# A change to a kernel

A Trainium2 kernel in raw Bass. Each change is traced through the code before it is run; then its result is given, and at the end why.

## The inputs

From the reference program:

~~~python
kernel_name = 'mk_macaron_d1_jaxref_r8_043eac'
_drawn_inputs = setup_inputs
def setup_inputs(seed: int=0):
    np.random.seed(seed)
    _w = jnp.asarray
    def _L0_attn_setup():
        import jax, jax.numpy as jnp
        import numpy as np
        from jax import lax
        N_EMBD = 128
        N_HEAD = 16
        HEAD_DIM = N_EMBD // N_HEAD
        EPS = 1e-06
        B, T = (4, 256)
        def _feature_map(x):
            return jax.nn.elu(x) + 1.0
        key = jax.random.key(seed)
        ks = jax.random.split(key, 5)
        scale = 1.0 / np.sqrt(N_EMBD)
        return {'x': jax.random.normal(ks[0], (B, T, N_EMBD), jnp.float32), 'W_attn': jax.random.normal(ks[1], (N_EMBD, 3 * N_EMBD), jnp.float32) * scale, 'b_attn': jax.random.normal(ks[2], (3 * N_EMBD,), jnp.float32) * 0.01, 'W_proj': jax.random.normal(ks[3], (N_EMBD, N_EMBD), jnp.float32) * scale, 'b_proj': jax.random.normal(ks[4], (N_EMBD,), jnp.float32) * 0.01}
    _L0_attn_in = _L0_attn_setup()
    def _L0_ffn_setup():
        import jax, jax.numpy as jnp
        import numpy as np
        B, S = (4, 64)
        H = 128
        I = 352
        E = 8
        K = 2
        IS = 176
        key = jax.random.key(seed)
        ks = jax.random.split(key, 8)
        def init(k, shape, fan_in):
            return (jax.random.normal(k, shape, jnp.float32) / np.sqrt(fan_in)).astype(jnp.float32)
        return {'hidden_states': jax.random.normal(ks[0], (B, S, H), jnp.float32), 'gate_w': init(ks[1], (H, E), H), 'Wg': init(ks[2], (E, H, I), H), 'Wu': init(ks[3], (E, H, I), H), 'Wd': init(ks[4], (E, I, H), I), 'Sg': init(ks[5], (H, IS), H), 'Su': init(ks[6], (H, IS), H), 'Sd': init(ks[7], (IS, H), IS)}
    _L0_ffn_in = _L0_ffn_setup()
    _d = {'L0_attn_x': _L0_attn_in['x'], 'L0_attn_W_attn': _L0_attn_in['W_attn'], 'L0_attn_b_attn': _L0_attn_in['b_attn'], 'L0_attn_W_proj': _L0_attn_in['W_proj'], 'L0_attn_b_proj': _L0_attn_in['b_proj'], 'L0_ffn_gate_w': _L0_ffn_in['gate_w'], 'L0_ffn_Wg': _L0_ffn_in['Wg'], 'L0_ffn_Wu': _L0_ffn_in['Wu'], 'L0_ffn_Wd': _L0_ffn_in['Wd'], 'L0_ffn_Sg': _L0_ffn_in['Sg'], 'L0_ffn_Su': _L0_ffn_in['Su'], 'L0_ffn_Sd': _L0_ffn_in['Sd']}
    _x0 = _d['L0_attn_x']
    _d['L0_attn_x'] = jax.random.normal(jax.random.fold_in(jax.random.key(seed), 1), (32, 256, 128), dtype=_x0.dtype)
    del _x0
    return _d
def setup_inputs(seed=0):
    import zlib
    import numpy as np
    out = dict(_drawn_inputs(seed))
    spreads = {}
    factors = {'L0_attn_b_attn': 3.526, 'L0_attn_b_proj': 3.795}
    for name, (base, spread) in spreads.items():
        noise = np.random.default_rng([zlib.crc32(name.encode()), seed]).standard_normal(out[name].shape)
        drawn = base * np.exp(spread * noise) if base else spread * noise
        out[name] = jnp.asarray(drawn.astype(out[name].dtype))
    for name, factor in factors.items():
        out[name] = (out[name] * factor).astype(out[name].dtype)
    return out
~~~

## The kernel

This version passes the check below. Parts that the changes do not touch are left out, as marked.

~~~python
import math
from contextlib import ExitStack
import concourse.bass as bass
from concourse import mybir
F32, F16, I32, U32 = mybir.dt.float32, mybir.dt.float16, mybir.dt.int32, mybir.dt.uint32
ALU = mybir.AluOpType
ACT = mybir.ActivationFunctionType
AX = mybir.AxisListType
P = 128
D = 128
E = 8
K = 2
# ... lines 13 to 17 left out
NJ = 4
# ... lines 19 to 23 left out
NBLK = T * K // BLK + E
# ... lines 25 to 32 left out
NOTOK = float(1 << 20)
SX, SWT, SH, SY, SBIAS = 10, 8, 2, 4, 10
SF = SX + SWT
ONE_ROW = 32
EPS_LN, EPS_DEN = 1e-5, 1e-6
# ... lines 38 to 43 left out
def macaron(nc, x, w_attn, b_attn, w_proj, b_proj, gate_w, wg, wu, wd, sg, su, sd, out):
    ctx = ExitStack()
    with ctx:
        def sb(name, shape, dt=F32):
            return ctx.enter_context(nc.sbuf_tensor(name, shape, dt))
# ... lines 49 to 52 left out
        routed = nc.dram_tensor("routed_rows", (ROWS, WORDS), F32).ap()
        result = nc.dram_tensor("expert_results", (K * T, D), F32).ap()
        X = sb("X", [P, T // P * D])
        PR = sb("PR", [P, NG * NJ * K])
        WGU = sb("WGU", [P, 2, 2 * E * FP], F16)
        WG, WU = WGU[:, :, 0:E * FP], WGU[:, :, E * FP:2 * E * FP]
        WD = sb("WD", [P, 2, E * NC * D], F16)
        GW = sb("GW", [P, 2, E], F16)
        SGW = sb("SGW", [P, 2, FS], F16)
        SUW = sb("SUW", [P, 2, FS], F16)
        SDW = sb("SDW", [P, 2, SC * D], F16)
        AW = sb("AW", [P, 2, 3 * D], F16)
        PW = sb("PW", [P, 2, D], F16)
        WSIZE = E * NC * D
        space = sb("space", [P, 3 * WSIZE])
        expert_w = [space[:, w * WSIZE:(w + 1) * WSIZE] for w in range(3)]
        taken = [0]
        def reused(pattern, **sizes):
            n, at = 1, taken[0]
            for size in sizes.values():
                n *= size
            taken[0] += n
            return space[:, at:at + n].rearrange(pattern, **sizes)
        prod = sb("prod", [P, 2, KVW])
        small_w = prod[:, :, :].rearrange("p a w -> p (a w)")
        bias_f = sb("bias_f", [P, 4 * D])
        bias_l = sb("bias_l", [P, 4 * D], F16)
        bias = sb("bias", [P, 4 * D], F16)
        rows_a = sb("rows_a", [P, P], F16)
        rows_p = sb("rows_p", [P, P], F16)
        ident = sb("ident", [P, P], F16)
        ident32 = sb("ident32", [P, P])
        exp_shift = sb("exp_shift", [P, 1])
        before = sb("before", [P, P], F16)
        ones16 = sb("ones16", [P, P], F16)
        upto = sb("upto", [P, P])
        ones32 = sb("ones32", [P, P])
        expert_no = sb("expert_no", [P, NJ, E])
        block_no = sb("block_no", [P, NBLK])
        base = sb("base", [P, E])
        base_i = sb("base_i", [P, E], I32)
        region0 = sb("region0", [P, E])
        pad_rows = sb("pad_rows", [P, HALVES, WORDS])
        xn = sb("xn", [P, 2, NJ, D])
        stats = sb("stats", [P, 4, NJ, 6])
        mv = sb("mv", [P, 4, NJ, 2])
        var = sb("var", [P, 4, NJ])
        rstd = sb("rstd", [P, 4, NJ])
        shift = sb("shift", [P, 4, NJ])
        newton = sb("newton", [P, 4, NJ])
        row = [sb(f"row{v}", [P, NJ, WORDS]) for v in range(ROWS_AHEAD)]
        xT = [sb(f"xT{u}", [P, 2, GT], F16) for u in range(2)]
        lg = sb("lg", [P, NJ, E])
        top = sb("top", [P, NJ, E])
        which = sb("which", [P, NJ, E], U32)
# ... lines 108 to 114 stand in the diff
        ssil = sb("ssil", [SW, SC, GT])
        sh32 = sb("sh32", [SW, SC, GT])
        shT = sb("shT", [SW, 2, SC, GT], F16)
        nb = sb("nb", [P, E])
        nbi = sb("nbi", [P, E], I32)
        cum = sb("cum", [P, E])
        past = sb("past", [P, NBLK, E])
        eb = sb("eb", [P, NBLK])
        startb = sb("startb", [P, NBLK])
        rowf = sb("rowf", [P, NBLK])
        row_i = sb("row_i", [P, NBLK], I32)
        exp_i = sb("exp_i", [P, NBLK + 2], I32)
        xe = [sb(f"xe{v}", [P, HALVES, WORDS]) for v in range(XE)]
        eT = [sb(f"eT{u}", [P, 2, BLK], F16) for u in range(2)]
        esil = [sb(f"esil{u}", [P, NC * BLK]) for u in range(2)]
        eh32 = [sb(f"eh32{u}", [P, NC * BLK]) for u in range(2)]
        ehT = [sb(f"ehT{u}", [P, 2, NC, BLK], F16) for u in range(2)]
        ey = [sb(f"ey{u}", [P, HALVES, D]) for u in range(2)]
        places = sb("places", [P, NBLK * HALVES])
        eidx = [sb(f"eidx{u}", [P, HALVES], U32) for u in range(2)]
        carrier = sb("carrier", [P, 2])
        ticket = sb("ticket", [P, ROWS_AHEAD])
        Y = [reused("p (j k d) -> p j k d", j=NJ, k=K, d=D) for u in range(2)]
        YL = [space[:, u * K * GT:(u + 1) * K * GT].rearrange("p (j k d) -> p j k d", j=NJ, k=K) for u in range(LAST)]
        xa = sb("xa", [P, 2, NJ, D], F16)
        xaT = sb("xaT", [P, 2, GT], F16)
        expo = sb("expo", [P, 2, 2, 2 * D])
        qk = sb("qk", [P, 2, 2, 2 * D])
        val = sb("val", [P, 2, 2, HEADS, VD])
        kv = reused("p (q a w) -> p q a w", q=2, a=2, w=KVW)
        num = reused("p (j h v) -> p j h v", j=NJ, h=HEADS, v=VD)
        rden = sb("rden", [P, NJ, HEADS])
        y32 = reused("p (j d) -> p j d", j=NJ, d=D)
        yaT = sb("yaT", [P, 2, GT], F16)
        is_row = sb("is_row", [P, 2])
        ffn = [0]
        PSUM = ps("PSUM", [P, 8 * 512])
        def bank(n, m=1):
            return PSUM[:, 512 * n:512 * (n + m)]
        PT = bank(0).bitcast(F16)
        PL = bank(1)
        PG = [bank(2), bank(3)]
        PS = [[(bank(2), bank(4)), (bank(3), bank(5))], [(bank(2), bank(3)), (bank(2), bank(3))]]
        HIDDEN = [bank(4, 2)[0:SW, :].rearrange("p (c t) -> p c t", c=SC), sh32[:, :, :]]
        PQKV = bank(2, 2).rearrange("p (a c) -> p a c", a=2)
        PT32 = bank(0)
        PXN = bank(7).rearrange("p (j d) -> p j d", j=NJ)
        POS = [bank(6), bank(4)]
        KV0 = (3 * 512 - KVW) // 2
        PKV = bank(5, 3)[:, KV0:KV0 + KVW]
        PE_T = bank(7).bitcast(F16)
        PE_Y = bank(6)
        s_small_weights, s_first_tokens, s_tokens = sem("s_small_weights"), sem("s_first_tokens"), sem("s_tokens")
        s_filled, s_constants, s_weights_low, s_weights_high = sem("s_filled"), sem("s_constants"), sem("s_weights_low"), sem("s_weights_high")
# ... lines 169 to 187 left out
        s_combined, s_weighed, s_deviations = sem("s_combined"), sem("s_weighed"), sem("s_deviations")
# ... lines 189 to 191 left out
        s_y, s_y_high, s_y_turned, s_yaT, s_projected, s_attention_added = (
            sem("s_y"), sem("s_y_high"), sem("s_y_turned"), sem("s_yaT"), sem("s_projected"), sem("s_attention_added"))
        s_stored = sem("s_stored")
        def wait(eng, s, v):
            if not isinstance(v, int) or v > 0:
# ... lines 197 to 237 left out
        def weight_parts(w, b):
            if not isinstance(w, int) or w < 2:
# ... lines 240 to 242 left out
            v, e, q = expert_w[2].rearrange("p (e c h) -> p e c h", e=E, c=NC), slice(2 * b, 2 * b + 2), FI - 2 * P
# ... lines 244 to 251 left out
        def _(sp):
# ... lines 253 to 297 left out
            def results(g, h):
                return result[bass.ds(g * (GT * K) + h * (GT * K // 2), GT * K // 2), :].rearrange("(j p k) d -> p j k d", p=P, k=K)
# ... lines 300 to 330 left out
        def _(pool):
# ... lines 332 to 337 left out
            pool.memset(ident[:, :], 0.0)
# ... lines 339 to 348 left out
            pool.affine_select(out=ident[:, :], in_=ident[:, :], compare_op=ALU.not_equal, fill=1.0, base=0,
# ... lines 350 to 364 left out
            for v in range(ROWS_AHEAD):
                pool.iota(row[v][:, :, WORDS - 2], [[K * TILE, NJ]], base=(v if v < 2 else v - ROWS_AHEAD) * K * GT, channel_multiplier=K,
                          allow_small_or_imprecise_dtypes=True)
            pool.drain().then_inc(s_constants, 1)
            def scatter(n, u):
                pool.wait_ge(s_placed_rows, n + 1)
                pool.wait_ge(s_row_words, n + 1)
                pool.tensor_tensor(ticket[:, u:u + 1], ones32[:, 0:1], ones32[:, 0:1], ALU.mult).then_inc(s_ticket, 1)
                for k in range(K):
# ... lines 374 to 376 left out
            def results(n, u):
                pool.wait_ge(s_block_results, n + 1)
                pool.tensor_tensor(carrier[:, u:u + 1], ones32[:, 0:1], ones32[:, 0:1], ALU.mult).then_inc(s_carrier, 1)
                for h in range(HALVES):
                    pool.indirect_dma_start(result, bass.IndirectOffsetOnAxis(ap=eidx[u][:, h:h + 1], axis=0),
                                            ey[u][:, h, :], None, bounds_check=K * T - 1, oob_is_err=False
# ... lines 383 to 386 left out
            def outer(m, q, a):
                pool.wait_ge(s_features, m * 2 + (q + 1))
                k4 = qk[:, q, a, D:2 * D].rearrange("p (h j i) -> p h j i", h=HEADS, j=1).to_broadcast([P, HEADS, VD, HD])
                v4 = val[:, q, a, :, :].rearrange("p h (j i) -> p h j i", i=1).to_broadcast([P, HEADS, VD, HD])
                pool.tensor_tensor(kv[:, q, a, :].rearrange("p (h j i) -> p h j i", h=HEADS, j=VD), k4, v4, ALU.mult
                                   ).then_inc(s_outer, 1)
            def combine(g, u):
                pool.wait_ge(s_weighed, g - 1)
                for k in range(K):
                    pool.tensor_tensor(X3(g), X3(g), Y[u][:, :, k, :], ALU.add)
# ... lines 397 to 400 left out
            for f in range(2):
# ... lines 402 to 404 left out
                else:
                    def step(m, u, route, attend, ready, settle):
# ... lines 407 to 412 left out
                        if ready and not (isinstance(m, int) and m in (-2, NG - 3)):
# ... lines 414 to 424 left out
                for v in range(ROWS_AHEAD):
                    pool.wait_ge(s_scattered[v], 16 * K * NJ * (NG // ROWS_AHEAD + (NG // 2 if f and v < 2 else 0)))
# ... lines 427 to 432 left out
        def _(act):
            def part(dst, src):
                return act.activation(dst, src, ACT.Copy, scale=float(2 ** SWT))
            def expert_weights(w, b):
                if not isinstance(w, int):
# ... lines 438 to 444 left out
            def normalize(dst, slot, g):
                xs = X3(g)
                for j in range(NJ):
                    act.activation(dst[:, j, :], xs[:, j, :], ACT.Identity, scale=rstd[:, slot, j:j + 1],
                                   bias=shift[:, slot, j:j + 1])
                act.drain()
            def norm_first(g, v, known):
                act.wait_ge(s_deviations, known)
                wait(act, s_norm_low, g)
                normalize(PXN, v, g)
            def high_first(g, v):
                wait(act, s_scattered[v], (g - v) * (16 * K * NJ // ROWS_AHEAD))
                act.activation(row[v][:, :, 0:D // 2].bitcast(F16), PXN, ACT.Copy).then_inc(s_norm_high, 1)
            def norm(n, u, g):
                act.wait_ge(s_deviations, g + (NG + 3))
                normalize(xn[:, 0, :, :], 0, g)
            def high(n, u, g):
                act.wait_ge(s_scattered[u], (g - u) * (16 * K * NJ // 2) + 16 * K * NJ * NG // ROWS_AHEAD)
# ... lines 463 to 466 left out
            def shared_silu(n, c):
                act.wait_ge(s_shared_gates, n * UNITS + (c + 1))
                act.activation(ssil[:, c, :], PS[ffn[0]][c][0][0:SW, :], ACT.Silu,
                               scale=2.0 ** -(SX + SWT)).then_inc(s_shared_silu, 1)
# ... lines 471 to 474 left out
            def tanh(n):
                act.wait_ge(s_margin, n + 1)
                act.activation(th[:, :], margin[:, :], ACT.Tanh, scale=0.5 * 2.0 ** -(SX + SWT)).then_inc(s_tanh, 1)
            def words(n, v, g):
                tanh(n)
                act.activation(row[v][:, :, WORDS - 1], which[:, :, 0], ACT.Copy)
                if not isinstance(n, int) or n >= ROWS_AHEAD:
                    act.activation(row[v][:, :, WORDS - 2], row[v][:, :, WORDS - 2], ACT.Copy,
                                   bias=float((2 if ffn[0] else ROWS_AHEAD) * K * GT))
                act.drain()
                pr = PR[:, cols(g, NJ * K)].rearrange("p (j k) -> p j k", k=K)
                for k in range(K):
                    last = act.activation(pr[:, :, k], th[:, :], ACT.Copy, scale=0.5 - k, bias=0.5)
                last.then_inc(s_row_words, 1)
            def norm_high(m):
                act.wait_ge(s_deviations, m + (NG + 1))
# ... lines 491 to 502 left out
            def weigh(g, u):
                act.wait_ge(s_Y[u], (g - u) * (16 * K // 2) + 16 * K)
                for k in range(K):
                    for j in range(NJ):
                        last = act.activation(Y[u][:, j, k, :], Y[u][:, j, k, :], ACT.Copy,
                                              scale=PR[:, cols(g, NJ * K, j * K + k, 1)])
                last.then_inc(s_weighed, 1)
            def weigh_last(g, u):
                act.wait_ge(s_YL[u], (g - u) * (16 * K // LAST) + 16 * K)
                for j in range(NJ):
                    last = act.activation(YL[u][:, j, 1, :], YL[u][:, j, 1, :], ACT.Copy,
                                          scale=PR[:, cols(g, NJ * K, j * K + 1, 1)])
                last.then_inc(s_weighed, 1)
            def y_high(m):
                act.wait_ge(s_y_turned, m + 1)
                act.activation(yaT[:, 0, :], PT32[:, :], ACT.Copy, scale=float(2 ** SY)).then_inc(s_y_high, 1)
            def silu(n, u):
                act.wait_ge(s_block_products, n + 1)
                act.activation(esil[u][:, :], PSUM[:, 1536 * u:1536 * u + 768], ACT.Silu,
                               scale=2.0 ** -(SX + SWT)).then_inc(s_block_silu, 1)
# ... lines 523 to 552 left out
            def first_ffn(n, v, i=None, b=None):
                u = v % 2
                edge = isinstance(n, int)
# ... lines 556 to 571 left out
            def streams(m, u, route, attend, ready, settle):
# ... lines 573 to 575 left out
                if ready and not (isinstance(m, int) and m in (-2, NG - 3)):
# ... lines 577 to 602 left out
            for w, n in ((GW, E), (SGW, FS), (SUW, FS), (AW, 3 * D), (PW, D)):
# ... lines 604 to 626 left out
        def _(pe):
# ... lines 628 to 631 left out
            def transpose_group(src, s):
                for part in range(2):
                    for j in range(NJ):
                        mm = pe.transpose(PT[:, part * GT + j * P:part * GT + (j + 1) * P], src(part, j), ident[:, :])
# ... lines 636 to 645 left out
            def logits(n, u):
# ... lines 647 to 649 left out
                for j in range(NJ):
                    t = slice(j * P, (j + 1) * P)
# ... lines 652 to 654 left out
            def gate_up(n, u, c):
                gates, ups = PS[ffn[0]][c]
                w = slice(c * SW, (c + 1) * SW)
# ... lines 658 to 666 left out
            def positions(n):
                pe.wait_ge(s_chosen, n + 1)
                pos = PL[:, 64:64 + (NJ + 1) * E]
                ch = chosen[:, :, :].rearrange("p j e -> p (j e)")
                pe.matmul(pos[:, 0:NJ * E], before[:, :], ch, start=True, stop=False, skip_group_check=True)
                for d in range(1, NJ + 1):
                    mm = pe.matmul(pos[:, d * E:(NJ + 1) * E], ones16[:, :], ch[:, 0:(NJ + 1 - d) * E], start=False,
                                   stop=(d == NJ), skip_group_check=True)
                mm.then_inc(s_positions, 1)
            def down(n, m=None):
# ... lines 677 to 679 left out
                else:
                    pe.wait_ge(s_attention_added, m + 1)
                for j in range(NJ):
                    t = slice(j * P, (j + 1) * P)
                    for c in range(SC):
                        h = slice(c * D, (c + 1) * D)
                        mm = product(POS[ffn[0]][:, j * D:(j + 1) * D], [shT[:, 0, c, t], shT[:, 1, c, t]],
                                     [SDW[0:SW, 0, h], SDW[0:SW, 1, h]], start=(c == 0), stop=(c == SC - 1))
                mm.then_inc(s_shared_out, 1)
            def attention_transposes(m):
                pe.wait_ge(s_attn_low, m + 1)
                if not isinstance(m, int) or m > 1:
# ... lines 692 to 695 left out
            def qkv_products(m, q, a):
                j = 2 * q + a
                if q == 0:
                    pe.wait_ge(s_xaT, m + 1)
                    if not isinstance(m, int) or m > 2:
# ... lines 701 to 707 left out
                t = slice(j * P, (j + 1) * P)
                pe.matmul(PG[a][:, 0:3 * D], rows_a[:, :], bias[:, 0:3 * D], start=True, stop=False)
                product(PG[a][:, 0:3 * D], [xaT[:, 0, t], xaT[:, 1, t]], [AW[:, 0, :], AW[:, 1, :]], start=False
# ... lines 711 to 720 left out
            def y_transposes(m, route):
# ... lines 722 to 726 left out
                for j in range(NJ):
                    mm = pe.transpose(PT32[:, j * P:(j + 1) * P], y32[:, j, :], ident32[:, :])
                mm.then_inc(s_y_turned, 1)
            def project(m):
                pe.wait_ge(s_yaT, m + 1)
                if not isinstance(m, int) or m > 1:
                    pe.wait_ge(s_shared_added, m + (NG - 1))
                pe.matmul(POS[1], rows_p[:, :], bias[:, 3 * D:4 * D].rearrange("p (j d) -> p j d", j=1).to_broadcast([P, NJ, D]),
                          start=True, stop=False)
                for j in range(NJ):
                    t = slice(j * P, (j + 1) * P)
                    mm = product(POS[ffn[0]][:, j * D:(j + 1) * D], [yaT[:, 0, t], yaT[:, 1, t]], [PW[:, 0, :], PW[:, 1, :]],
                                 start=False, stop=(j == NJ - 1))
                mm.then_inc(s_projected, 1)
            def block_transposes(n, v):
                pe.wait_ge(s_block_rows[v], (n - v) * (16 // XE) + 16)
                wait(pe, s_block_T, n)
                for part in range(2):
                    for h in range(HALVES):
                        at = part * BLK + h * P
                        mm = pe.transpose(PE_T[:, at:at + P],
                                          xe[v][:, h, part * D // 2:(part + 1) * D // 2].bitcast(F16), ident[:, :])
                mm.then_inc(s_block_turned, 1)
            numbers = [pe.alloc_register(f"number{v}") for v in range(XE)]
            def read_number(m, v):
                pe.reg_load([numbers[v]], exp_i[0:1, bass.ds(m, 1)])
            def number(v):
                return pe.snap(numbers[v], min_val=0, max_val=E - 1)
            def block_gate_up(n, u, e, ahead=None, v=0):
                pe.wait_ge(s_block_T, n + 1)
                wait(pe, s_block_hidden, n - 1)
                for W, o in ((WG, 0), (WU, NC * BLK)):
                    if o and ahead is not None:
                        read_number(ahead, v)
                    for c in range(NC):
                        w = [W[:, a, bass.ds(e * FP + c * P, P)] for a in range(2)]
                        at = 1536 * u + o + c * BLK
                        mm = product(PSUM[:, at:at + BLK], w, [eT[u][:, 0, :], eT[u][:, 1, :]])
                mm.then_inc(s_block_products, 1)
            def block_down(n, u, e):
                pe.wait_ge(s_block_low, n + 1)
                wait(pe, s_block_results, n)
                for h in range(HALVES):
                    t = slice(h * P, (h + 1) * P)
                    for c in range(NC):
                        w = [WD[:, a, bass.ds(e * (NC * D) + c * D, D)] for a in range(2)]
                        mm = product(PE_Y[:, h * D:(h + 1) * D], [ehT[u][:, 0, c, t], ehT[u][:, 1, c, t]], w,
                                     start=(c == 0), stop=(c == NC - 1))
                mm.then_inc(s_block_out, 1)
            def experts(f):
                n0, n1 = f * NBLK, (f + 1) * NBLK
                PASS = 2 * XE
                def step(m, v, e, turn=True, down=True, read=True):
                    n, u, w = m + n0, v % 2, (v + 1) % XE
                    if turn:
                        block_transposes(n + 1, w)
                    block_gate_up(n, u, e[v], m + 1 if read else None, w)
                    if read:
                        e[w] = number(w)
                    if down:
                        block_down(n - 2, u, e[v - 2])
                read_number(0, 0)
                e = [number(0)] * XE
                block_transposes(n0, 0)
                step(0, 0, e, down=False)
                step(1, 1, e, down=False)
                with pe.Fori(0, (NBLK - 4) // PASS) as i:
                    e = [number(v) for v in range(XE)]
                    for b in range(PASS):
                        step(i * PASS + (2 + b), (2 + b) % XE, e)
                e = [number(v) for v in range(XE)]
                for m in range(2 + (NBLK - 4) // PASS * PASS, NBLK):
# ... lines 799 to 807 stand in the diff
                u = v % 2
                edge = isinstance(n, int)
                logits(n, u)
                if not edge or n < NG - 1:
                    transposes(n + 1, (v + 1) % 4)
                gate_up(n, u, 0)
                positions(n)
                gate_up(n, u, 1)
                if not edge or n > 0:
                    down(n - 1)
                if not edge or n < NG - 1:
                    pe.wait_ge(s_xT, n + 2)
                    keep_warm(4)
            def streams(m, u, route, attend, ready, settle):
                n = m + NG
                if settle:
                    last = isinstance(m, int) and m >= NG - 1
                    if last:
                        pe.wait_ge(s_shared_hidden, (n - 1) * UNITS)
                    else:
                        pe.wait_ge(s_qkv_parts, (m + 1) * 2 + 2)
                        pe.wait_ge(s_features, (m + 1) * 2 + 2)
# ... lines 830 to 836 stand in the diff
                    running_sums(m + 1, 1, 0)
                if ready:
                    attention_transposes(m + 2)
                    for a in range(2):
                        qkv_products(m + 2, 0, a)
                if attend:
                    running_sums(m + 1, 1, 1)
                if route:
                    transposes(n, u, m, ready)
                if ready:
                    for a in range(2):
                        qkv_products(m + 2, 1, a)
                if settle:
                    if isinstance(m, int) and m == NG:
                        pe.wait_ge(s_shared_added, n - 1)
                        down(n - 1, m - 1)
                    else:
                        down(n - 1, m)
                if route:
                    if settle:
                        pe.wait_ge(s_placed_rows, n)
                    logits(n, u)
                if attend:
                    y_transposes(m + 1, route)
                if ready:
                    running_sums(m + 2, 0, 0)
                if attend:
                    project(m + 1)
                if route:
                    positions(n)
            ffn[0] = 0
            transposes(0, 0)
            groups(pe, first_ffn)
            down(NG - 1)
            phase_end(pe, 1)
            experts(0)
            phase_end(pe, 2)
            ffn[0] = 1
            streams_of(pe, streams)
            phase_end(pe, 3)
            experts(1)
            phase_end(pe, 4)
        @block.vector
        def _(dve):
            def low(dst, src, high, scale):
                return dve.scalar_tensor_tensor(out=dst, in0=src, scalar=float(2 ** scale), in1=high,
                                                op0=ALU.mult, op1=ALU.subtract)
            def e3(ap, n):
                return ap.rearrange("p (e i) -> p e i", e=E)[:, :, 0:n]
            dve.memset(WGU[:, :, :].rearrange("p a (e i) -> p (a e) i", e=2 * E)[:, :, FI:FP], 0.0)
            for a in range(2):
                dve.memset(WD[FI - 2 * P:P, a, :].rearrange("p (e c h) -> p e c h", e=E, c=NC)[:, :, NC - 1, :], 0.0)
            dve.drain().then_inc(s_weights_low, 1)
            def expert_weights(w, b, done):
                dve.wait_ge(s_weights_high, done)
                for dst, src in weight_parts(w, b):
                    low(dst[1], src, dst[0], SWT)
            def moments(slot, g):
                xs = X3(g)
                for j in range(NJ):
                    dve.bn_stats(stats[:, slot, j, :], xs[:, j, :])
                dve.drain()
                for j in range(NJ):
                    dve.bn_aggr(mv[:, slot, j, :], stats[:, slot, j, :])
            def deviations(count, first=0, last=2):
                q = slice(first, last)
                v, y, a = var[:, q, :], rstd[:, q, :], newton[:, q, :]
                dve.drain()
                dve.tensor_scalar(v, mv[:, q, :, 1], EPS_LN, 2.0 ** (-2 * SX), ALU.add, ALU.mult)
                dve.drain()
                dve.tensor_scalar(y.bitcast(I32), v.bitcast(I32), -0.5, float(0x5f3759df), ALU.mult, ALU.add)
                dve.drain()
                for _ in range(3):
                    dve.tensor_tensor(a, y, y, ALU.mult)
                    dve.drain()
                    dve.scalar_tensor_tensor(out=a, in0=a, scalar=-0.5, in1=v, op0=ALU.mult, op1=ALU.mult)
                    dve.drain()
                    dve.scalar_tensor_tensor(out=y, in0=a, scalar=1.5, in1=y, op0=ALU.add, op1=ALU.mult)
# ... lines 915 to 920 stand in the diff
                dve.tensor_reduce(lg[:, :, :], PL[:, 0:NJ * 2 * E].rearrange("p (j b e) -> p j e b", j=NJ, b=2), AX.X, ALU.add)
                dve.drain()
                for j in range(NJ):
                    dve.max(top[:, j, :], lg[:, j, :])
                dve.drain()
                for j in range(NJ):
                    dve.max_index(which[:, j, :], top[:, j, :], lg[:, j, :])
                dve.tensor_tensor(margin[:, :], top[:, :, 0], top[:, :, 1], ALU.subtract).then_inc(s_margin, 1)
                dve.drain()
                dve.tensor_tensor(pick[:, :, :, :],
                                  expert_no[:, :, :].rearrange("p (k j) e -> p k j e", k=1).to_broadcast([P, K, NJ, E]),
                                  which[:, :, 0:K].rearrange("p j (k e) -> p k j e", e=1).to_broadcast([P, K, NJ, E]),
                                  ALU.is_equal)
                dve.drain()
                dve.tensor_tensor(chosen[:, :, :], pick[:, 0, :, :], pick[:, 1, :, :], ALU.add).then_inc(s_chosen, 1)
            def place(n, u, g):
# ... lines 937 to 946 stand in the diff
                dve.tensor_reduce(idx[u][:, :, :], pk[:, :, :, :], AX.X, ALU.max).then_inc(s_placed_rows, 1)
            def shared(n, c):
                dve.wait_ge(s_shared_silu, n * UNITS + (c + 1))
                dve.wait_ge(s_shared_ups, n * UNITS + (c + 1))
                dve.scalar_tensor_tensor(out=HIDDEN[ffn[0]][:, c, :], in0=PS[ffn[0]][c][1][0:SW, :], scalar=2.0 ** (SH - SX - SWT),
                                         in1=ssil[:, c, :], op0=ALU.mult, op1=ALU.mult).then_inc(s_shared_hidden, 1)
            def shared_low(n):
                dve.wait_ge(s_shared_high, n + 1)
                low(shT[:, 1, :, :], HIDDEN[ffn[0]], shT[:, 0, :, :], 0).then_inc(s_shared_low, 1)
            def shared_add(n, g):
                dve.wait_ge(s_shared_out, n + 1)
                xg = X[:, cols(g, GT)]
                dve.scalar_tensor_tensor(out=xg, in0=POS[ffn[0]], scalar=0.5 * 2.0 ** -(SH + SWT), in1=xg,
                                         op0=ALU.mult, op1=ALU.add).then_inc(s_shared_added, 1)
            def ends():
                dve.drain()
                dve.tensor_copy(base_i[:, :], base[:, :]).then_inc(s_row_ends, 1)
            def tables():
                dve.tensor_tensor(nb[:, :], base[:, :], region0[:, :], ALU.subtract)
                dve.drain()
                dve.tensor_scalar(nb[:, :], nb[:, :], float(BLK - 1), None, ALU.add)
                dve.drain()
                dve.tensor_copy(nbi[:, :], nb[:, :])
                dve.drain()
                dve.tensor_single_scalar(nbi[:, :], nbi[:, :], BLK.bit_length() - 1, ALU.arith_shift_right)
                dve.drain()
                dve.tensor_copy(nb[:, :], nbi[:, :])
                dve.drain()
                dve.tensor_copy(cum[:, 0:1], nb[:, 0:1])
                for e in range(1, E):
                    dve.drain()
                    dve.tensor_tensor(cum[:, e:e + 1], cum[:, e - 1:e], nb[:, e:e + 1], ALU.add)
                dve.drain()
                dve.tensor_tensor(past[:, :, :], block_no[:, :].rearrange("p (b e) -> p b e", e=1).to_broadcast([P, NBLK, E]),
                                  cum[:, :].rearrange("p (b e) -> p b e", b=1).to_broadcast([P, NBLK, E]), ALU.is_ge)
                dve.drain()
                dve.tensor_reduce(eb[:, :], past[:, :, :], AX.X, ALU.add)
                dve.drain()
                dve.tensor_tensor(past[:, :, :], past[:, :, :],
                                  nb[:, :].rearrange("p (b e) -> p b e", b=1).to_broadcast([P, NBLK, E]), ALU.mult)
                dve.drain()
                dve.tensor_reduce(startb[:, :], past[:, :, :], AX.X, ALU.add)
                dve.drain()
                dve.tensor_tensor(rowf[:, :], block_no[:, :], startb[:, :], ALU.subtract)
                dve.drain()
                dve.tensor_scalar(startb[:, :], eb[:, :], float(REGION), None, ALU.mult)
                dve.drain()
                dve.scalar_tensor_tensor(out=rowf[:, :], in0=rowf[:, :], scalar=float(BLK), in1=startb[:, :],
                                         op0=ALU.mult, op1=ALU.add)
                dve.tensor_scalar(eb[:, :], eb[:, :], float(E - 1), None, ALU.min)
                dve.drain()
                dve.tensor_copy(row_i[:, :], rowf[:, :])
                dve.tensor_copy(exp_i[:, 0:NBLK], eb[:, :])
                dve.tensor_copy(base[:, :], region0[:, :])
            def block_mult(n, u):
                dve.wait_ge(s_block_silu, n + 1)
                at = 1536 * u + NC * BLK
                dve.scalar_tensor_tensor(out=eh32[u][:, :], in0=PSUM[:, at:at + NC * BLK], scalar=2.0 ** (SH - SX - SWT),
                                         in1=esil[u][:, :], op0=ALU.mult, op1=ALU.mult).then_inc(s_block_hidden, 1)
            def block_in(n, v, m):
                dve.wait_ge(s_block_turned, n + 1)
                dve.tensor_copy(eT[v % 2][:, :, :], PE_T[:, 0:2 * BLK].rearrange("p (a t) -> p a t", a=2)).then_inc(s_block_T, 1)
                dve.scalar_tensor_tensor(out=places[:, cols(m, HALVES)], in0=xe[v][:, :, WORDS - 1], scalar=eb[:, bass.ds(m, 1)],
                                         in1=xe[v][:, :, WORDS - 2], op0=ALU.not_equal, op1=ALU.add).then_inc(s_block_places, 1)
# ... lines 1011 to 1034 left out
            def combine_first(g):
                dve.wait_ge(s_Y[g], 16 * K)
                xs = X3(g)
                for k in range(K):
                    for j in range(NJ):
                        dve.scalar_tensor_tensor(out=xs[:, j, :], in0=Y[g][:, j, k, :],
                                                 scalar=PR[:, cols(g, NJ * K, j * K + k, 1)], in1=xs[:, j, :],
                                                 op0=ALU.mult, op1=ALU.add)
                    last = dve.drain()
                last.then_inc(s_combined, 1)
            def combine_last(g, u):
                dve.wait_ge(s_YL[u], (g - u) * (16 * K // LAST) + 16 * K)
                xs = X3(g)
                for j in range(NJ):
                    dve.scalar_tensor_tensor(out=xs[:, j, :], in0=YL[u][:, j, 0, :], scalar=PR[:, cols(g, NJ * K, j * K, 1)],
                                             in1=xs[:, j, :], op0=ALU.mult, op1=ALU.add)
                dve.drain()
                dve.wait_ge(s_weighed, g + (NG - 1))
                dve.tensor_tensor(xs, xs, YL[u][:, :, 1, :], ALU.add).then_inc(s_combined, 1)
# ... lines 1054 to 1057 left out
            def attend(m, q, a):
                j = 2 * q + a
                dve.wait_ge(s_running_sums, m * NJ + (j + 1))
                q4 = qk[:, q, a, 0:D].rearrange("p (h j i) -> p h j i", h=HEADS, j=1).to_broadcast([P, HEADS, VD, HD])
                dve.tensor_tensor(prod[:, a, :].rearrange("p (h j i) -> p h j i", h=HEADS, j=VD),
                                  PKV[:, :].rearrange("p (h j i) -> p h j i", h=HEADS, j=VD), q4, ALU.mult).then_inc(s_sums_read, 1)
                dve.drain()
                dve.tensor_reduce(num[:, j, :, :], prod[:, a, :].rearrange("p (h j i) -> p h j i", h=HEADS, j=VD),
                                  AX.X, ALU.add)
            def divide(m):
                dve.drain()
                dve.tensor_scalar(rden[:, :, :], num[:, :, :, HD], EPS_DEN * 4.0 ** SF, None, ALU.add)
# ... lines 1070 to 1072 left out
                dve.tensor_tensor(y32[:, :, :].rearrange("p j (h i) -> p j h i", h=HEADS), num[:, :, :, 0:HD],
                                  rden[:, :, :].rearrange("p j (h i) -> p j h i", i=1).to_broadcast([P, NJ, HEADS, HD]),
                                  ALU.mult).then_inc(s_y, 1)
            def y_low(m):
                dve.wait_ge(s_y_high, m + 1)
                low(yaT[:, 1, :], PT32[:, :], yaT[:, 0, :], SY).then_inc(s_yaT, 1)
            def attention_add(m):
                dve.wait_ge(s_projected, m + 1)
                xg = X[:, cols(m, GT)]
                dve.scalar_tensor_tensor(out=xg, in0=POS[ffn[0]], scalar=2.0 ** -(SY + SWT), in1=xg, op0=ALU.mult,
                                         op1=ALU.add).then_inc(s_attention_added, 1)
# ... lines 1084 to 1089 left out
            def first_ffn(n, v, i=None, b=None):
                u = v % 2
                edge = isinstance(n, int)
                choose(n, v, n)
                place(n, v, n)
                if edge and n == 0:
# ... lines 1096 to 1098 left out
                    deviations(2, 2, 4)
                if edge and n == NG - 1:
                    ends()
                    tables()
                shared(n, 0)
                shared(n, 1)
                if not edge or n < NG - 2:
                    row_low(n + 2, (v + 2) % 4)
                if not edge or n > 0:
                    shared_add(n - 1, n - 1)
                if edge and n == 0:
                    dve.wait_ge(s_tokens, 16 * (NG - 4))
                if edge and n < 2:
                    moments(2 * n, 2 * n + 4)
                    moments(2 * n + 1, 2 * n + 5)
                if not edge:
                    moments(b, n + 6)
                if (edge and n == 1) or b == 3:
                    deviations(4, 0, 4)
                shared_low(n)
                if not edge:
                    expert_weights(i, b, i * 4 + (b + 2))
                elif 10 <= n < 14:
                    expert_weights(2, n - 10, n)
            ffn[0] = 0
            moments(0, 0)
            moments(1, 1)
            deviations(2)
            dve.wait_ge(s_constants, 1)
            dve.wait_ge(s_weights_high, 1)
            o = 0
            for w, n in ((GW, E), (SGW, FS), (SUW, FS), (AW, 3 * D), (PW, D)):
                low(w[:, 1, :], small_w[:, o:o + n], w[:, 0, :], SWT)
                o += n
            low(SDW[0:SW, 1, :], small_w[0:SW, o:o + SC * D], SDW[0:SW, 0, :], SWT)
            low(bias_l[:, :], bias_f[:, :], bias[:, :], SBIAS)
            dve.drain()
            dve.tensor_scalar(bias_l[:, :], bias_l[:, :], is_row[:, 1:2], None, ALU.mult)
            dve.drain()
            dve.scalar_tensor_tensor(out=bias[:, :], in0=bias[:, :], scalar=is_row[:, 0:1], in1=bias_l[:, :],
                                     op0=ALU.mult, op1=ALU.add)
            dve.drain()
            dve.memset(bias[ONE_ROW:ONE_ROW + 1, 0:2 * D], 2.0 ** SBIAS)
            dve.memset(rows_a[ONE_ROW:ONE_ROW + 1, :], 2.0 ** (SF - SBIAS))
            dve.drain().then_inc(s_weights_low, 1)
            dve.tensor_copy(base[:, :], region0[:, :])
            row_low(0, 0)
            row_low(1, 1)
            groups(dve, first_ffn)
            shared_add(NG - 1, NG - 1)
            phase_end(dve, 1)
            experts(0)
            phase_end(dve, 2)
            def streams(m, u, route, attending, ready, settle):
                n = m + NG
                end = isinstance(m, int) and m == NG
# ... lines 1155 to 1161 stand in the diff
                    shared(n - 1, 0)
                if attending:
                    attend(m + 1, 0, 1)
                if settle:
                    shared(n - 1, 1)
                if attending:
                    attend(m + 1, 1, 0)
                if settle:
                    place(n - 1, 1 - u, m - 1)
                    if end:
                        ends()
                        tables()
                    shared_low(n - 1)
                if ready:
                    features(m + 2, 0)
                if ready and not (isinstance(m, int) and m == NG - 3):
                    dve.wait_ge(s_combined, m + 4)
                    moments(1, m + 3)
                if attending:
                    attend(m + 1, 1, 1)
                if ready:
                    features(m + 2, 1)
                if attending:
                    divide(m + 1)
                if settle:
                    shared_add(n - 1, m - 1)
                if route:
                    choose(n, u, m)
                if attending:
                    y_low(m + 1)
                if ready:
                    attend(m + 2, 0, 0)
                if attending:
                    attention_add(m + 1)
            ffn[0] = 1
            for u in range(2):
                dve.tensor_scalar(row[u][:, :, WORDS - 2], row[u][:, :, WORDS - 2], float(-K * (T - 2 * GT)), None, ALU.add)
            combine_first(0)
            moments(1, 0)
            streams_of(dve, streams)
            phase_end(dve, 3)
            experts(1)
            phase_end(dve, 4)
            with dve.Fori(0, NG // LAST) as i:
                for u in range(LAST):
                    combine_last(i * LAST + u, u)
_INS = ['L0_attn_x', 'L0_attn_W_attn', 'L0_attn_b_attn', 'L0_attn_W_proj', 'L0_attn_b_proj', 'L0_ffn_gate_w',
        'L0_ffn_Wg', 'L0_ffn_Wu', 'L0_ffn_Wd', 'L0_ffn_Sg', 'L0_ffn_Su', 'L0_ffn_Sd']
def kernel(**inputs):
    import numpy as _np
    import concourse.bacc as _bacc
    from concourse import mybir as _mybir
    from concourse.bass_utils import run_bass_kernel_spmd as _run
    nc = _bacc.Bacc("TRN2", target_bir_lowering=False, num_devices=1)
    arrays, args = {}, []
# ... lines 1217 to 1226 left out
~~~

## The check

Each version is built for the chip and then run in the instruction-level simulator with its race detector on. The run must end, and the outputs must be finite and agree with the reference within bounds. A version can fail by a data race, a semaphore race, a deadlock, NaN or inf, wrong values, a read of memory that it has not written, or a refusal by the build. The simulator fills memory that was never written with NaN and refuses most reads of bytes that still belong to an earlier tile.

## Change 1, to the kernel above

~~~diff
--- before.py
+++ after.py
@@ -108,7 +108,6 @@
         margin = sb("margin", [P, NJ])
         pick = sb("pick", [P, K, NJ, E])
         chosen = sb("chosen", [P, NJ, E], F16)
-        posb = sb("posb", [P, NJ, E])
         pk = sb("pk", [P, K, NJ, E])
         th = sb("th", [P, NJ])
         idx = [sb(f"idx{v}", [P, K, NJ], U32) for v in range(ROWS_AHEAD)]
@@ -799,9 +798,9 @@
                     step(m, m % XE, e, turn=m < NBLK - 1, read=m < NBLK - 1)
                 block_down(n1 - 2, 0, e[2])
                 block_down(n1 - 1, 1, e[3])
-            def keep_warm(count):
+            def keep_warm(count, to=bank(0)):
                 for _ in range(count):
-                    pe.matmul(bank(0), ident[:, :], AW[:, :, :].rearrange("p a n -> p (a n)")[:, 0:512], start=True, stop=True)
+                    pe.matmul(to, ident[:, :], AW[:, :, :].rearrange("p a n -> p (a n)")[:, 0:512], start=True, stop=True)
             pe.wait_ge(s_constants, 1)
             pe.wait_ge(s_weights_low, 2)
             def first_ffn(n, v, i=None, b=None):
@@ -830,7 +829,9 @@
                     gate_up(n - 1, 1 - u, 0)
                 if attend:
                     running_sums(m + 1, 0, 1)
-                    keep_warm(6)
+                    if not isinstance(m, int) or m > -1:
+                        pe.wait_ge(s_attention_added, m + 1)
+                    keep_warm(6, POS[1])
                 if settle:
                     gate_up(n - 1, 1 - u, 1)
                 if attend:
@@ -915,6 +916,26 @@
                     dve.drain()
                 dve.scalar_tensor_tensor(out=shift[:, q, :], in0=mv[:, q, :, 0], scalar=-1.0, in1=y, op0=ALU.mult,
                                          op1=ALU.mult).then_inc(s_deviations, count)
+            def deviations_later():
+                q = slice(0, 2)
+                work = PT32[:, 0:4 * 2 * NJ].rearrange("p (t q j) -> p t q j", t=4, q=2)
+                v, b, t, mean = work[:, 0, :, :], work[:, 1, :, :], work[:, 2, :, :], work[:, 3, :, :]
+                y = rstd[:, q, :]
+                dve.drain()
+                dve.tensor_scalar(v, mv[:, q, :, 1], EPS_LN, 2.0 ** (-2 * SX), ALU.add, ALU.mult)
+                dve.tensor_copy(mean, mv[:, q, :, 0])
+                dve.drain()
+                dve.tensor_scalar(y.bitcast(I32), v.bitcast(I32), -0.5, float(0x5f3759df), ALU.mult, ALU.add)
+                dve.drain()
+                for k in range(3):
+                    dve.tensor_tensor(b, v, y, ALU.mult)
+                    dve.drain()
+                    dve.scalar_tensor_tensor(out=t, in0=b, scalar=-0.5, in1=y, op0=ALU.mult, op1=ALU.mult)
+                    dve.drain()
+                    dve.scalar_tensor_tensor(out=y, in0=t, scalar=1.5, in1=y, op0=ALU.add, op1=ALU.mult)
+                    dve.drain()
+                dve.scalar_tensor_tensor(out=shift[:, q, :], in0=mean, scalar=-1.0, in1=y, op0=ALU.mult,
+                                         op1=ALU.mult).then_inc(s_deviations, 1)
             def choose(n, u, g):
                 wait(dve, s_row_words, n)
                 dve.wait_ge(s_logits, n + 1)
@@ -937,10 +958,10 @@
                 dve.wait_ge(s_positions, n + 1)
                 pos = PL[:, 64:64 + (NJ + 1) * E].rearrange("p (j e) -> p j e", j=NJ + 1)
                 bj = base[:, :].rearrange("p (j e) -> p j e", j=1).to_broadcast([P, NJ, E])
-                dve.tensor_tensor(posb[:, :, :], pos[:, 0:NJ, :], bj, ALU.add)
+                dve.tensor_tensor(pos[:, 0:NJ, :], pos[:, 0:NJ, :], bj, ALU.add)
                 dve.drain()
                 dve.tensor_tensor(base[:, :], base[:, :], pos[:, NJ, :], ALU.add)
-                pb = posb[:, :, :].rearrange("p (k j) e -> p k j e", k=1).to_broadcast([P, K, NJ, E])
+                pb = pos[:, 0:NJ, :].rearrange("p (k j) e -> p k j e", k=1).to_broadcast([P, K, NJ, E])
                 dve.tensor_tensor(pk[:, :, :, :], pick[:, :, :, :], pb, ALU.mult)
                 dve.drain()
                 wait(dve, s_ticket, n - 1)
@@ -1155,7 +1176,7 @@
                 if route:
                     moments(0, m)
                 if route or ready:
-                    deviations(1)
+                    deviations_later()
                 if isinstance(m, int) and m == -2:
                     combine_first(1)
                 if settle:
~~~

### Trace

**Step 1. Hunks.**
- `posb` is dropped (SBUF, 32 fp32 per partition less).
- `keep_warm` gains `to=bank(0)`.
- In `streams` on PE, `keep_warm(6)` now writes `POS[1]` = bank 4, behind a new `wait_ge(s_attention_added, m + 1)` when m is symbolic or m > -1.
- A new `deviations_later` on DVE puts its scratch in `PT32` (bank 0, columns 0 to 31) and uses `rstd`, `mv`, `shift` slots 0 and 1 and `s_deviations`.
- `place` adds the base in place in `PL` (bank 1, columns 64 to 95) and feeds `pk` from there.
- The call in `streams` on DVE changes from `deviations(1)` to `deviations_later()`.

**Step 2. `posb` removed.** Its printed uses are the write and the `pb` view, both in `place`, and both are replaced. Nothing printed still names it.

**Step 3. Legality of `place`.** `tensor_tensor(pos[:, 0:NJ, :], pos[:, 0:NJ, :], bj, ALU.add)` has one PSUM input and `base` from SBUF, with a 4-byte PSUM output. The Trainium skill's PSUM page allows a VectorE instruction at most one PSUM tensor input and requires 4-byte writes; both hold. `pk = pick * pb` has `pick` in SBUF and `pb` in PSUM. The base update reads `pos[:, NJ, :]`, columns 96 to 103, which the in-place add does not touch. `dve.drain()` stands between the add and both the rewrite of `base` and the read by `pk`.

**Step 4. Does PE write bank 1 while `place` still reads it?** The old code's last PL read was `base + pos[:, NJ, :]`; the new one is the `pk` multiply directly after it. PE's next writes are the logits of the following group. In `streams` with settle, `pe.wait_ge(s_placed_rows, n)` precedes `logits(n, u)`, and DVE raises that count on the `tensor_reduce` after `pk` and a drain.

In `first_ffn` the waits of `logits` are left out. Between the base add and the `s_placed_rows` increment, though, `place` has no other increment: only `pk`, a drain, a wait and the reduce. Any DVE increment that orders the base read before logits therefore comes after `pk` as well. The longer read adds no exposure.

`positions(n+1)` starts with `start=True` and waits `s_chosen`, which `choose(n+1)` raises after `place(n)` on DVE in program order. The in-place write disturbs no accumulation: the next group clears the written bits, and VectorE does not change them.

**Step 5. `keep_warm` operands.** `POS[1]` is [128, 512] fp32, one bank; the moving operand has 512 columns; `start=True, stop=True`. `bank` exists when the default is evaluated.

**Step 6. Is bank 4 free at `keep_warm(6, POS[1])`?** Users in phase 3 are `down` and `project` on PE and `shared_add` and `attention_add` on DVE. `PS[1]`, `PG` and `PQKV` are banks 2 and 3, `HIDDEN[1]` is SBUF, and `PKV` lies in banks 5 to 7.
- m = -1: no wait. Nothing in phase 3 has used bank 4 yet. In `experts(0)`, odd blocks put columns 1536 to 3071 there; `silu` and `block_mult` read them, and the last `block_down` on PE waits `s_block_low`, which follows that block's hidden product. The readers have finished.
- m = 0: the wait is for 1, that is `attention_add(0)`, run in DVE iteration -1.
- m = 5: the wait is for 6, `attention_add(5)` in DVE iteration 4. `shared_add` of that iteration stands earlier on DVE and `project(5)` has been consumed.
- m = NG-2: the wait is for NG-1, the last iteration with attend if attend ends at group NG-1.

No sum is live in bank 4 then: `project(m)` has been read, and `down(n - 1)` comes later in the iteration with its own `start=(c == 0)`. The warm result is overwritten, and PE writes land in issue order.

**Step 7. Can the new wait hang?** `attention_add(m)` ends DVE iteration m-1 and needs `s_projected >= m+1`, from `project(m)` in PE iteration m-1. DVE iteration m-1 also needs `running_sums(m, 1, *)` and `running_sums(m+1, 0, 0)`, issued in PE iteration m-1. Nothing it waits on is issued by PE after the new wait, so no cycle forms. `down` with a non-final m already used the same threshold later in that iteration.

**Step 8. Arithmetic of `deviations_later`.** `b = v*y`, `t = -0.5*b*y`, `y = (t+1.5)*y`: the same Newton step, regrouped, three times. `v` has the same scaling, and `mean` copies `mv[..., 0]`. 4*2*4 = 32 columns split into four [P, 2, 4] views. Every view is written before its first read, with drains between. Each instruction has at most one PSUM input: `v,y`; `b,y`; `t,y`; `mean,y`. Bitcasting `v` to I32 keeps 4-byte words. `s_deviations` still rises by 1 per call, on the `shift` instruction, after the last `y` and a drain.

**Step 9. Is bank 0 idle while DVE uses it?** Its phase-3 users are PE transposes into `PT`, `y_transposes` into `PT32`, their readers, and formerly the warm matmuls, which moved away.
- m = -2: banks 0 to 2 held even expert blocks. DVE's own `block_mult` waited on `silu`, and both follow the products.
- m = -1: `attention_transposes(0)` from iteration -2 was copied to `xaT`; PE's products wait `s_xaT`. DVE's `features(0, *)` body is left out, but pool's `outer` consumes `s_features`, and PE signals `s_qkv_products` for those products, so the chain runs behind the copy.
- m = 5: DVE's previous iteration ended with `y_low(5)`, which waited `s_y_high`, which waited `s_y_turned`. The transposes and ACT's read are done, DVE's own read precedes, and the function opens with `dve.drain()`. PE has no bank-0 write between `y_transposes(5)` and iteration 5's transposes.
- m = NG-1: `attention_add` no longer follows with new bank-0 work; iteration NG-2's y chain closes as above.

**Step 10. Can PE's next bank-0 write come too early?** `attention_transposes(m+2)` waits `s_attn_low >= m+3`. Its source is normalized by ACT after `norm_high(m+2)` waits `s_deviations >= m+2+NG+1`. Taking NG counts from phase 1, iteration m brings the count to NG+m+3, equal to that. The route transposes use `xn` from `norm`, which waits `g + (NG + 3)` with g = m, the same value. That increment rides on the instruction that last reads `mean`, so bank 0 is released by then. For m = NG-2, without ready, the route path alone gives the same bound, 2NG+1.

**Step 11. `rstd` and `shift` rewritten while ACT reads?** The first write to `rstd` stands at the same point of the DVE stream after the same predecessors. The previous iteration's `features` and `choose` depend on transposes of the normalized data, so ACT's reads are complete.

**Step 12. Weighing.** No fault found. The riskiest new access is the scratch in bank 0, shared with PE and ACT. It is closed before by `y_low`'s `dve.wait_ge(s_y_high, m + 1)` and after by ACT's `act.wait_ge(s_deviations, ...)` ahead of every transpose source. Residual doubt lies in the left-out `transposes` and `y_transposes` waits. The forecast is a pass.

Verdict before the run: it passes the check (chance of passing: 87 in 100).

### Result

The version passed the check. It also gave the right result on a Trainium2 chip.

## Why change 1 passed

A near version failed with a data race:

~~~text
RaceCondition: Single-core race (core 0)
READ(mv) without proper synchronization with prior op WRITE(mv) which is DVE instruction #883, but this READ is only synchronized with DVE instructions through #882.
Prior Instruction I-10834 : DVE BNStatsAggregate out=[dt.float32@mv_set+8:[[32, 128], [1, 2]]] in=[dt.float32@stats_set+24:[[96, 128], [1, 6]]] 
[cut]
~~~

From that version to this one:

~~~diff
--- before.py
+++ after.py
@@ -922,4 +922,5 @@
                 v, b, t, mean = work[:, 0, :, :], work[:, 1, :, :], work[:, 2, :, :], work[:, 3, :, :]
                 y = rstd[:, q, :]
+                dve.drain()
                 dve.tensor_scalar(v, mv[:, q, :, 1], EPS_LN, 2.0 ** (-2 * SX), ALU.add, ALU.mult)
                 dve.tensor_copy(mean, mv[:, q, :, 0])
~~~

The place where it could most easily have broken is the opening of `deviations_later`. In `streams`, `moments(0, m)` and `deviations_later()` follow one another on DVE where `route` holds, and `moments(1, 0)` stands directly before `streams_of(dve, streams)`. `moments` ends with `dve.bn_aggr(mv[:, slot, j, :], ...)` and has no drain after it, and the new function's first arithmetic reads `mv[:, q, :, 1]`, followed by `dve.tensor_copy(mean, mv[:, q, :, 0])`.

The line that keeps this right is the `dve.drain()` after `y = rstd[:, q, :]`. The near version differs by that one line. Its message names a READ of `mv` against the WRITE by DVE instruction #883, a BNStatsAggregate, with the read synchronized only through #882. The message fixes the write: `mv_set+8`, with 32 elements to a partition, is slot 1, j 0, so it belongs to `moments(1, 0)` ahead of `streams_of`; the cut text does not name the reader, which is likely the `tensor_scalar` computing `v`.

The deciding rule comes from the message and a skill page: the VectorE page says program order with its pipeline flush does not make a same-engine read-after-write safe. The replaced `deviations` carried the same protection, a `dve.drain()` before its own read of `mv`.

The scratch in bank 0 also holds: `y_low` waits `s_y_high` before it, and ACT's waits on `s_deviations` stand ahead of what PE next transposes there. From m = 0 on, the moved warm matmuls wait for `s_attention_added`.

The trace in hindsight. The forecast was right, but the line that the near version lacks was only touched: step 9 cites "the function opens with `dve.drain()`" for bank 0, and step 8 says "with drains between". Neither names the `mv` written by `bn_aggr` just before, the hazard that drain closes.

Step 8's sentence is true of the scratch views, since a drain stands between each one's write and its first read. Step 9 is false in "DVE's previous iteration ended with `y_low(5)`": `attend` and `attention_add(5)` follow `y_low(5)` there. It is also false in "`attention_add` no longer follows with new bank-0 work": `attention_add` reads `POS[ffn[0]]`, bank 4, and never works on bank 0. Step 12 is too wide in "ahead of every transpose source": `y_transposes` reads `y32`, which DVE's own `divide` writes later in the iteration.

Steps 4, 9, 10 and 11 rest partly on left-out waits or bodies; the result settles these for the simulator's race detector.

To carry over. When a Vector-engine helper is copied under a new name, check that its first read of a buffer written by the preceding Vector instructions still has a drain or a semaphore wait in front, since program order alone does not protect it.
